# PSUM bank hand-over between the tensor engine and its readers in a software-pipelined window-attention and convolution kernel

A Trainium2 kernel in raw Bass, reviewed for correctness before it was run.

## The reference

~~~python
import numpy as np
import jax
import jax.numpy as jnp
def _softmax(x, axis=-1):
    return jax.nn.softmax(x, axis=axis)
def _gelu(x):
    return jax.nn.gelu(x, approximate=True)
def _silu(x):
    return jax.nn.silu(x)
def _sigmoid(x):
    return jax.nn.sigmoid(x)
def _layernorm(x, axis=-1, eps=1e-5):
    m = jnp.mean(x, axis=axis, keepdims=True)
    v = jnp.var(x, axis=axis, keepdims=True)
    return (x - m) / jnp.sqrt(v + eps)
def _scatter_add(tgt, idx, src, axis=0):
    return tgt.at[idx].add(src)
def _segment_sum(src, seg, n):
    return jax.ops.segment_sum(src, seg, n)
kernel_name = 'mk_conv_seq_d2_conv_nhwc96_e85510'
def setup_inputs(seed: int = 0):
    np.random.seed(seed)
    _w = jnp.asarray
    def _rec_inputs():
        import jax
        import jax.numpy as jnp
        _gk = jax.random.key(seed)
        x = -0.000357 + 1 * jax.random.normal(jax.random.fold_in(_gk, 1), (16, 112, 112, 96), jnp.float32)
        return x
    x = _rec_inputs()
    def _L0_conv_setup():
        import jax, jax.numpy as jnp
        import numpy as np
        WS = 7
        SHIFT = 3
        EPS = 0.0001
        def _layer_norm(x, g, b):
            mu = x.mean(-1, keepdims=True)
            var = ((x - mu) ** 2).mean(-1, keepdims=True)
            return (x - mu) / jnp.sqrt(var + EPS) * g + b
        def _relative_position_index(ws):
            coords = np.stack(np.meshgrid(np.arange(ws), np.arange(ws), indexing='ij'))
            cf = coords.reshape(2, -1)
            rel = cf[:, :, None] - cf[:, None, :]
            rel = rel.transpose(1, 2, 0)
            rel[:, :, 0] += ws - 1
            rel[:, :, 1] += ws - 1
            rel[:, :, 0] *= 2 * ws - 1
            return rel.sum(-1)
        def _attn_mask(H, W, ws, shift):
            img = np.zeros((H, W), dtype=np.int32)
            cnt = 0
            for hs in (slice(0, -ws), slice(-ws, -shift), slice(-shift, None)):
                for vs in (slice(0, -ws), slice(-ws, -shift), slice(-shift, None)):
                    img[hs, vs] = cnt
                    cnt += 1
            m = img.reshape(H // ws, ws, W // ws, ws).transpose(0, 2, 1, 3).reshape(-1, ws * ws)
            mask = np.where(m[:, :, None] != m[:, None, :], -100.0, 0.0).astype(np.float32)
            return mask
        key = jax.random.key(seed)
        ks = jax.random.split(key, 8)
        B, H, W, C = (16, 112, 112, 96)
        nH, hidden = (3, 4 * C)
        table = (2 * WS - 1) ** 2
        s = 0.02
        return {'x': jax.random.normal(ks[0], (B, H, W, C), jnp.float32), 'qkv_w': jax.random.normal(ks[1], (C, 3 * C), jnp.float32) * s, 'qkv_b': jnp.zeros((3 * C,), jnp.float32), 'proj_w': jax.random.normal(ks[2], (C, C), jnp.float32) * s, 'proj_b': jnp.zeros((C,), jnp.float32), 'rel_bias': jax.random.normal(ks[3], (table, nH), jnp.float32) * s, 'ln1_g': jnp.ones((C,), jnp.float32), 'ln1_b': jnp.zeros((C,), jnp.float32), 'ln2_g': jnp.ones((C,), jnp.float32), 'ln2_b': jnp.zeros((C,), jnp.float32), 'fc1_w': jax.random.normal(ks[4], (C, hidden), jnp.float32) * s, 'fc1_b': jnp.zeros((hidden,), jnp.float32), 'fc2_w': jax.random.normal(ks[5], (hidden, C), jnp.float32) * s, 'fc2_b': jnp.zeros((C,), jnp.float32)}
    _L0_conv_all = _L0_conv_setup()
    _L0_conv_in = {k: v for k, v in _L0_conv_all.items() if k in ('qkv_w', 'qkv_b', 'proj_w', 'proj_b', 'rel_bias', 'ln1_g', 'ln1_b', 'ln2_g', 'ln2_b', 'fc1_w', 'fc1_b', 'fc2_w', 'fc2_b', )}
    del _L0_conv_all
    def _L1_conv_setup():
        import jax, jax.numpy as jnp
        import numpy as np
        from jax import lax
        BN_EPS = 0.001
        DN = ('NHWC', 'HWIO', 'NHWC')
        key = jax.random.key(seed)
        ks = jax.random.split(key, 8)
        B, H, W, C = (16, 224, 224, 96)
        K = 3
        x = jax.random.normal(ks[0], (B, H, W, C), dtype=jnp.float32)
        dw_kernel = jax.random.normal(ks[1], (K, K, 1, C), dtype=jnp.float32) * 0.1
        dw_bias = jnp.zeros((C,), dtype=jnp.float32)
        pw_kernel = jax.random.normal(ks[2], (1, 1, C, C), dtype=jnp.float32) * 0.1
        pw_bias = jnp.zeros((C,), dtype=jnp.float32)
        gamma = jax.random.uniform(ks[3], (C,), dtype=jnp.float32, minval=0.5, maxval=1.5)
        beta = jax.random.normal(ks[4], (C,), dtype=jnp.float32) * 0.1
        moving_mean = jax.random.normal(ks[5], (C,), dtype=jnp.float32) * 0.1
        moving_var = jax.random.uniform(ks[6], (C,), dtype=jnp.float32, minval=0.5, maxval=1.5)
        return {'x': x, 'dw_kernel': dw_kernel, 'dw_bias': dw_bias, 'pw_kernel': pw_kernel, 'pw_bias': pw_bias, 'gamma': gamma, 'beta': beta, 'moving_mean': moving_mean, 'moving_var': moving_var}
    _L1_conv_all = _L1_conv_setup()
    _L1_conv_in = {k: v for k, v in _L1_conv_all.items() if k in ('dw_kernel', 'dw_bias', 'pw_kernel', 'pw_bias', 'gamma', 'beta', 'moving_mean', 'moving_var', )}
    del _L1_conv_all
    return {
        "x": x,
        "L0_conv_qkv_w": _L0_conv_in["qkv_w"],
        "L0_conv_qkv_b": _L0_conv_in["qkv_b"],
        "L0_conv_proj_w": _L0_conv_in["proj_w"],
        "L0_conv_proj_b": _L0_conv_in["proj_b"],
        "L0_conv_rel_bias": _L0_conv_in["rel_bias"],
        "L0_conv_ln1_g": _L0_conv_in["ln1_g"],
        "L0_conv_ln1_b": _L0_conv_in["ln1_b"],
        "L0_conv_ln2_g": _L0_conv_in["ln2_g"],
        "L0_conv_ln2_b": _L0_conv_in["ln2_b"],
        "L0_conv_fc1_w": _L0_conv_in["fc1_w"],
        "L0_conv_fc1_b": _L0_conv_in["fc1_b"],
        "L0_conv_fc2_w": _L0_conv_in["fc2_w"],
        "L0_conv_fc2_b": _L0_conv_in["fc2_b"],
        "L1_conv_dw_kernel": _L1_conv_in["dw_kernel"],
        "L1_conv_dw_bias": _L1_conv_in["dw_bias"],
        "L1_conv_pw_kernel": _L1_conv_in["pw_kernel"],
        "L1_conv_pw_bias": _L1_conv_in["pw_bias"],
        "L1_conv_gamma": _L1_conv_in["gamma"],
        "L1_conv_beta": _L1_conv_in["beta"],
        "L1_conv_moving_mean": _L1_conv_in["moving_mean"],
        "L1_conv_moving_var": _L1_conv_in["moving_var"],
    }
def reference(x, L0_conv_qkv_w, L0_conv_qkv_b, L0_conv_proj_w, L0_conv_proj_b, L0_conv_rel_bias, L0_conv_ln1_g, L0_conv_ln1_b, L0_conv_ln2_g, L0_conv_ln2_b, L0_conv_fc1_w, L0_conv_fc1_b, L0_conv_fc2_w, L0_conv_fc2_b, L1_conv_dw_kernel, L1_conv_dw_bias, L1_conv_pw_kernel, L1_conv_pw_bias, L1_conv_gamma, L1_conv_beta, L1_conv_moving_mean, L1_conv_moving_var):
    import jax
    import jax.numpy as jnp
    def _L0_conv_ref(x, qkv_w, qkv_b, proj_w, proj_b, rel_bias, ln1_g, ln1_b, ln2_g, ln2_b, fc1_w, fc1_b, fc2_w, fc2_b):
        import jax, jax.numpy as jnp
        import numpy as np
        WS = 7
        SHIFT = 3
        EPS = 0.0001
        def _layer_norm(x, g, b):
            mu = x.mean(-1, keepdims=True)
            var = ((x - mu) ** 2).mean(-1, keepdims=True)
            return (x - mu) / jnp.sqrt(var + EPS) * g + b
        def _relative_position_index(ws):
            coords = np.stack(np.meshgrid(np.arange(ws), np.arange(ws), indexing='ij'))
            cf = coords.reshape(2, -1)
            rel = cf[:, :, None] - cf[:, None, :]
            rel = rel.transpose(1, 2, 0)
            rel[:, :, 0] += ws - 1
            rel[:, :, 1] += ws - 1
            rel[:, :, 0] *= 2 * ws - 1
            return rel.sum(-1)
        def _attn_mask(H, W, ws, shift):
            img = np.zeros((H, W), dtype=np.int32)
            cnt = 0
            for hs in (slice(0, -ws), slice(-ws, -shift), slice(-shift, None)):
                for vs in (slice(0, -ws), slice(-ws, -shift), slice(-shift, None)):
                    img[hs, vs] = cnt
                    cnt += 1
            m = img.reshape(H // ws, ws, W // ws, ws).transpose(0, 2, 1, 3).reshape(-1, ws * ws)
            mask = np.where(m[:, :, None] != m[:, None, :], -100.0, 0.0).astype(np.float32)
            return mask
        B, H, W, C = x.shape
        nH = rel_bias.shape[-1]
        hd = C // nH
        N = WS * WS
        nW = H // WS * (W // WS)
        scale = hd ** (-0.5)
        shortcut = x
        xn = _layer_norm(x, ln1_g, ln1_b)
        xs = jnp.roll(xn, shift=(-SHIFT, -SHIFT), axis=(1, 2))
        wins = xs.reshape(B, H // WS, WS, W // WS, WS, C)
        wins = wins.transpose(0, 1, 3, 2, 4, 5).reshape(-1, N, C)
        qkv = wins @ qkv_w + qkv_b
        qkv = qkv.reshape(-1, N, 3, nH, hd).transpose(2, 0, 3, 1, 4)
        q, k, v = (qkv[0] * scale, qkv[1], qkv[2])
        attn = jnp.einsum('whnd,whmd->whnm', q, k)
        ridx = _relative_position_index(WS)
        bias = rel_bias[jnp.asarray(ridx.reshape(-1))].reshape(N, N, nH).transpose(2, 0, 1)
        attn = attn + bias[None]
        mask = jnp.asarray(_attn_mask(H, W, WS, SHIFT))
        attn = attn.reshape(B, nW, nH, N, N) + mask[None, :, None]
        attn = jax.nn.softmax(attn, axis=-1).reshape(-1, nH, N, N)
        out = jnp.einsum('whnm,whmd->whnd', attn, v)
        out = out.transpose(0, 2, 1, 3).reshape(-1, N, C)
        out = out @ proj_w + proj_b
        out = out.reshape(B, H // WS, W // WS, WS, WS, C)
        out = out.transpose(0, 1, 3, 2, 4, 5).reshape(B, H, W, C)
        out = jnp.roll(out, shift=(SHIFT, SHIFT), axis=(1, 2))
        x = shortcut + out
        y = _layer_norm(x, ln2_g, ln2_b)
        y = jax.nn.gelu(y @ fc1_w + fc1_b)
        y = y @ fc2_w + fc2_b
        return x + y
    def _L1_conv_ref(x, dw_kernel, dw_bias, pw_kernel, pw_bias, gamma, beta, moving_mean, moving_var):
        import jax, jax.numpy as jnp
        import numpy as np
        from jax import lax
        BN_EPS = 0.001
        DN = ('NHWC', 'HWIO', 'NHWC')
        C = x.shape[-1]
        stride = 1
        y = jax.nn.relu(x)
        y = lax.conv_general_dilated(y, dw_kernel, window_strides=(stride, stride), padding='SAME', dimension_numbers=DN, feature_group_count=C)
        y = y + dw_bias
        y = lax.conv_general_dilated(y, pw_kernel, window_strides=(1, 1), padding='SAME', dimension_numbers=DN)
        y = y + pw_bias
        inv = gamma * lax.rsqrt(moving_var + BN_EPS)
        y = y * inv + (beta - moving_mean * inv)
        return y
    def _gn(v, G=32, eps=1e-5):
        B_, H_, W_, C_ = v.shape
        g = v.reshape(B_, H_, W_, G, C_ // G)
        m = jnp.mean(g, axis=(1, 2, 4), keepdims=True)
        s = jnp.var(g, axis=(1, 2, 4), keepdims=True)
        return ((g - m) / jnp.sqrt(s + eps)).reshape(v.shape)
    def _ln_c(v, eps=1e-6):
        m = jnp.mean(v, axis=-1, keepdims=True)
        s = jnp.var(v, axis=-1, keepdims=True)
        return (v - m) / jnp.sqrt(s + eps)
    def _ln_t(v, eps=1e-5):
        m = jnp.mean(v, axis=-1, keepdims=True)
        s = jnp.var(v, axis=-1, keepdims=True)
        return (v - m) / jnp.sqrt(s + eps)
    def _to_tokens(v):
        B_, H_, W_, C_ = v.shape
        return v.reshape(B_, H_ * W_, C_)
    def _from_tokens(t, like):
        return t.reshape(like.shape)
    x = _L0_conv_ref(x, L0_conv_qkv_w, L0_conv_qkv_b, L0_conv_proj_w, L0_conv_proj_b, L0_conv_rel_bias, L0_conv_ln1_g, L0_conv_ln1_b, L0_conv_ln2_g, L0_conv_ln2_b, L0_conv_fc1_w, L0_conv_fc1_b, L0_conv_fc2_w, L0_conv_fc2_b)
    x = _L1_conv_ref(x, L1_conv_dw_kernel, L1_conv_dw_bias, L1_conv_pw_kernel, L1_conv_pw_bias, L1_conv_gamma, L1_conv_beta, L1_conv_moving_mean, L1_conv_moving_var)
    return x
_drawn_inputs = setup_inputs
def setup_inputs(seed=0):
    import zlib
    import numpy as np
    out = dict(_drawn_inputs(seed))
    spreads = {'L0_conv_qkv_b': (0.0, 0.589),
     'L0_conv_proj_b': (0.0, 0.1),
     'L0_conv_ln1_g': (1.0, 0.6),
     'L0_conv_ln1_b': (0.0, 0.8),
     'L0_conv_ln2_g': (1.0, 0.6),
     'L0_conv_ln2_b': (0.0, 2.0),
     'L0_conv_fc1_b': (0.0, 0.483),
     'L0_conv_fc2_b': (0.0, 0.1),
     'L1_conv_dw_bias': (0.0, 0.1),
     'L1_conv_pw_bias': (0.0, 0.1)}
    factors = {'L0_conv_qkv_w': 8.0, 'L0_conv_proj_w': 3.779, 'L0_conv_rel_bias': 8.0}
    for name, (base, spread) in spreads.items():
        noise = np.random.default_rng([zlib.crc32(name.encode()), seed]).standard_normal(out[name].shape)
        drawn = base * np.exp(spread * noise) if base else spread * noise
        out[name] = jnp.asarray(drawn.astype(out[name].dtype))
    for name, factor in factors.items():
        out[name] = (out[name] * factor).astype(out[name].dtype)
    return out
~~~

## The kernel before

This version failed with a data race:

~~~text
PsumBankConflict: PSUM bank conflict (core 0): PE WRITE(bank6) and the earlier DVE READ(bank6) both use PSUM bank 6, partitions 0-31, and nothing orders them: the earlier instruction is DVE instruction #72 and engine PE is only synchronized with DVE instructions through #71. Two engines may not access one 2048-byte PSUM bank within the same 32-partition quadrant at the same time, reads included and whether or not their bytes overlap (here partitions 0-127 on DVE and 0-48 on PE): the bank is one single-ported RAM per partition and the hardware does not arbitrate. On trn2 the NEFF runs to completion and NRT reports TRAINIUM_NC_ERROR_TYPE_PSUM_COLLISION (NRT_EXEC_COMPLETED_WITH_ERR, code 1004), a colliding read can return corrupted data and a colliding Activation or DVE write is mostly dropped; measured for every pairing of a PE write, an Activation read or write and a DVE read or write in one block, clean across quadrants and across banks. Order the two with a semaphore wait, or put them on different banks. (neuron-cc's scheduler fences such pairs, in a pass concourse does not run; Tile serializes the accesses to each PSUM bank.)
Prior Instruction I-81689 : DVE TensorCopy wait:S[v_psum]>=1 out=[dt.float32@vw_set:[[1536, 128], [1, 384]]] in=[dt.float32@bank6_set:[[512, 128], [1, 384]]]  update:S[v_ready]++1
[cut]
~~~

Parts that the change does not touch are left out, as marked.

~~~python
from contextlib import ExitStack
import numpy as np
import concourse.bass as bass
from concourse import mybir
ALU = mybir.AluOpType
ACT = mybir.ActivationFunctionType
F32 = mybir.dt.float32
AX_X = mybir.AxisListType.X
WS, SHIFT = 7, 3
NT = WS * WS
HW, C, HEADS = 112, 96, 3
HD = C // HEADS
NWIN = HW // WS
TOK = WS * HW
PT_ = WS * NWIN
HALF = TOK // 2
HID = 4 * C
MC = HID // 128
PAIRS = NWIN // 2
PAIR = 64 + NT
SLOTS = HEADS * PAIRS
QUADS = PAIRS // 2
HALVES = ((0, 4), (4, 3))
SCALE = float(HD) ** -0.5
PACKED = ((("q", 1), ("q", 2), ("q", 0), ("k", 0)), (("q", 0), ("k", 0), ("q", 1), ("q", 2)))
HEAD_OF = ((1, 0), (2, 2), (0, 1))
ROWS_OF = ((0, 0), (1, 3), (2, 2))
APART = 2
LN_EPS, BN_EPS = 1e-4, 1e-3
MASKED = -100.0
MAP_W = HW + 2
AREA = 10
AREAS = 6
TOP_ROWS, LOW_ROWS = 5, 2
ACT_NORM = HALVES[0][1]
BIAS_LOADS = NT + 1
UNROLL = 4
def swin_conv_kernel(nc, x, qkv_w, qkv_b, proj_w, proj_b, rel_bias_rt, ln1_g, ln1_b, ln2_g, ln2_b,
                     fc1_w, fc1_b, fc2_w, fc2_b, dw_kernel, dw_bias, pw_kernel, pw_bias, gamma, beta,
                     moving_mean, moving_var, eye, rolled_eye, mask, head_blocks, out):
    B = x.shape[0]
    NS = B * NWIN
# ... lines 43 to 65 left out
    with ExitStack() as ctx:
        def sb(name, *shape):
            return ctx.enter_context(nc.sbuf_tensor(name, list(shape), F32))
        def sem(name):
            return ctx.enter_context(nc.semaphore(name))
# ... lines 71 to 107 left out
        ln = [{name: sb(f"{name}{i}", PT_, *shape) for name, shape in
               (("stats", (WS, 6)), ("sum", (WS,)), ("diff", (WS,)), ("dev", (WS,)), ("between", (WS,)),
                ("within", (WS,)), ("minus_mean", (WS,)), ("var_eps", (WS,)), ("rstd", (WS,)),
                ("offset", (WS,)))} for i in (1, 2)]
        bank = [ctx.enter_context(nc.psum_tensor(f"bank{i}", [128, 512], F32)) for i in range(8)]
        const_loaded, rows_loaded = sem("const_loaded"), sem("rows_loaded")
        bias_loaded, row_moved = sem("bias_loaded"), sem("row_moved")
        pool_cleared, dve_set, pe_set, pool_set = sem("pool_cleared"), sem("dve_set"), sem("pe_set"), sem("pool_set")
        dve_cleared, row_step = sem("dve_cleared"), sem("row_step")
        x_loaded = [sem(f"x_loaded{i}") for i in range(4)]
        out_stored = [sem(f"out_stored{i}") for i in range(2)]
        xt_psum, q_psum, k_psum, v_psum = sem("xt_psum"), sem("q_psum"), sem("k_psum"), sem("v_psum")
        s_psum, pt_psum, o_psum, proj_psum = sem("s_psum"), sem("pt_psum"), sem("o_psum"), sem("proj_psum")
        x1t_psum, h_psum, y_psum = sem("x1t_psum"), sem("h_psum"), sem("y_psum")
        pw_psum = sem("pw_psum")
        xt_ready, q_ready, k_copied, exp_done = sem("xt_ready"), sem("q_ready"), sem("k_copied"), sem("exp_done")
        k0_moved, half_scored = sem("k0_moved"), sem("half_scored")
        pt_ready, o_ready, x1t_ready = sem("pt_ready"), sem("o_ready"), sem("x1t_ready")
        h_ready, ymap_ready, out_ready = sem("h_ready"), sem("ymap_ready"), sem("out_ready")
        xn_ready, x1n_ready = sem("xn_ready"), sem("x1n_ready")
        s_biased, max_ready, sum_done, rec_ready = sem("s_biased"), sem("max_ready"), sem("sum_done"), sem("rec_ready")
        v_ready, x1_ready = sem("v_ready"), sem("x1_ready")
        stats_done = [sem("stats1_done"), sem("stats2_done")]
        parts_done = [sem("parts1_done"), sem("parts2_done")]
        halves_done = [sem("halves1_done"), sem("halves2_done")]
        ln_ready = [sem("ln1_ready"), sem("ln2_ready")]
        tap_done = sem("tap_done")
        shifted, p_ready = sem("shifted"), sem("p_ready")
        rstd_done = [sem("rstd1_done"), sem("rstd2_done")]
        scale_ready = [sem("scale1_ready"), sem("scale2_ready")]
        xn_rest, x1n_rest = sem("xn_rest"), sem("x1n_rest")
        bias0 = hT[:, 0, 0:HEADS * NT]
        maskt = hT[:, 1, 0:4 * NT].rearrange("p (a b m) -> p a b m", a=2, b=2)
        pw_raw = hT[0:C, 2, 0:C]
        qkv_raw = hT[0:C, 2, C:4 * C]
        proj_row = hT[0:1, 2, 4 * C:5 * C]
        w1_raw = x1T[:, 0:HID]
        rows = x1[0:1, 0].rearrange("p j f -> p (j f)")
        proj_b_row, pw_b_row, beta_row, mean_row = (
            rows[:, i * C:(i + 1) * C] for i in range(4))
        scratch = x1n[0:1].rearrange("p j f -> p (j f)")
        row_a, row_b, pw_row = (scratch[:, i * C:(i + 1) * C] for i in range(3))
        ones, bn_diag = xn[0:C, 0], xn[0:C, 1]
        var_eps, inv_std, bn_factor = (xn[0:C, 2, i:i + 1] for i in range(3))
        block = ctx.enter_context(nc.Block())
        @block.sync
        def _(sp):
            const = [
                (ident[:], eye), (roll[:], rolled_eye), (maskt, mask),
                (qkv_raw, qkv_w), (wproj[0:C], proj_w), (w1_raw, fc1_w),
                (w2[:], fc2_w.rearrange("(m p) n -> p m n", p=128)),
                (pw_raw, pw_kernel.rearrange("a b i o -> (a b i) o")),
                (taps[:], dw_kernel),
                (bqkv_raw[0:C, 3], qkv_b),
                (bfc1[:], fc1_b),
            ] + [(cols[:, i:i + 1], v.rearrange("(f u) -> f u", u=1))
                 for i, v in enumerate((ln1_g, ln1_b, ln2_g, ln2_b, fc2_b, dw_bias, gamma, moving_var))]
            for u in range(2):
                for g, (kind, h) in enumerate(PACKED[u]):
                    const.append((bqkv_raw[g * HD:(g + 1) * HD, u], qkv_b[h * HD:(h + 1) * HD]))
                const.append((bqkv_raw[64 * u:64 * u + 64, 2], qkv_b[HD:C]))
            for dst, src in const:
                sp.dma_start(dst, src).then_inc(const_loaded, 16)
            for dst, src in ((proj_b_row, proj_b), (pw_b_row, pw_bias), (beta_row, beta),
                             (mean_row, moving_mean)):
                sp.dma_start(dst, src.rearrange("(u f) -> u f", u=1)).then_inc(rows_loaded, 16)
            def load(t, phase):
                s = t + 4
                if not has(s):
                    return
                slot = phase
                wait(sp, x1_ready, nth(t, 2, 1))
                image, k = s // NWIN, s % NWIN
                first = (image * HW + k * WS + SHIFT) * NWIN
                wrapped = (image * HW + (k + 1) % NWIN * WS) * NWIN
                top = (WS - SHIFT) * NWIN
                dst = x_in[:, slot].rearrange("p j f -> p (j f)")
                sp.dma_start(dst[0:top], x_chunks[first:first + top]).then_inc(x_loaded[slot], 16)
                sp.dma_start(dst[top:PT_], x_chunks[wrapped:wrapped + PT_ - top]).then_inc(x_loaded[slot], 16)
            def store(t, phase):
                i = t - 4
                if not has(i):
                    return
                slot = phase % 2
                wait(sp, out_ready, nth(i, 2, 1))
                image, k = i // NWIN, (i + 1) % NWIN
                top = image * HW + k * WS + 2
                low = image * HW + (k + 1) % NWIN * WS
                for row, at, n in ((top, 0, TOP_ROWS), (low, TOP_ROWS, LOW_ROWS)):
                    sp.dma_start(out_rows[row:row + n].rearrange("r w f -> w r f"),
                                 o_tile[:, slot, at:at + n]).then_inc(out_stored[slot], 16)
            def move_keys(t):
                if not has(t + 1):
                    return
                for u, (a, b) in enumerate(((96, 64), (32, 0))):
                    wait(sp, q_ready, nth(t + 1, 2, u))
                    sp.dma_start(k0[b:b + HD, :], qk[a:a + HD, u * HALF:(u + 1) * HALF]).then_inc(k0_moved, 16)
            def step(t, phase):
                move_keys(t)
                store(t, phase)
                load(t, phase)
            load(-4, 0)
            load(-3, 1)
            load(-2, 2)
            sp.wait_ge(dve_set, 6)
            sp.dma_start(wproj[C:C + 1], proj_row).then_inc(row_moved, 16)
            sp.wait_ge(dve_set, 11)
            sp.dma_start(wpw[C:C + 1], pw_row).then_inc(row_moved, 16)
            sp.wait_ge(pool_cleared, 1)
            side = 2 * WS - 1
            for jx in range(WS):
                for ry in range(WS):
                    n = jx * WS + ry
                    src = rel_bias_rt[:, WS - 1 - jx:side - jx, WS - 1 - ry:side - ry]
                    sp.dma_start(bias0[n:n + 1], src).then_inc(bias_loaded, 16)
            sp.wait_ge(bias_loaded, 16 * NT)
            sp.dma_start(bias0[64:64 + NT], bias0[0:NT]).then_inc(bias_loaded, 16)
            sp.wait_ge(dve_cleared, 2)
            steps(sp, step, first=-1)
            stores = [(NS + 1) // 2, NS // 2]
            sp.wait_ge(out_stored[1], 32 * stores[0])
            sp.wait_ge(out_stored[0], 32 * stores[1])
        @block.tensor
        def _(pe):
            pe.wait_ge(dve_cleared, 1)
            pe.wait_ge(const_loaded, 16 * 29)
            pe.wait_ge(rows_loaded, 16 * 4)
            for u in range(2):
                for g, (kind, h) in enumerate(PACKED[u]):
                    at = (0 if kind == "q" else C) + h * HD
                    pe.matmul(bank[0][g * HD:(g + 1) * HD, u:u + 1], qkv_raw[:, at:at + HD], cols[:, 1:2],
                              start=True, stop=True)
                pe.matmul(bank[0][64 * u:64 * u + 64, 2:3], qkv_raw[:, C + HD:2 * C], cols[:, 1:2],
                          start=True, stop=True)
            pe.matmul(bank[0][0:C, 3:4], qkv_raw[:, 2 * C:], cols[:, 1:2], start=True, stop=True)
            for m in range(MC):
                pe.matmul(bank[1][:, m:m + 1], w1_raw[:, m * 128:(m + 1) * 128], cols[:, 3:4], start=True, stop=True)
            pe.matmul(bank[2][0:1, 0:C], cols[:, 5:6], pw_raw, start=True, stop=True).then_inc(pe_set, 1)
            pe.wait_ge(dve_set, 3)
            pe.matmul(bank[3][0:1, 0:C], bqkv[0:C, 3:4], wproj[0:C], start=True, stop=True).then_inc(pe_set, 1)
            pe.wait_ge(dve_set, 10)
            pe.matmul(bank[4][0:C, 0:C], ones, bn_diag, start=True, stop=True).then_inc(pe_set, 1)
            pe.wait_ge(dve_set, 12)
            pe.wait_ge(row_moved, 32)
            pe.wait_ge(pool_cleared, 2)
            pe.wait_ge(dve_cleared, 2)
            def scores(t):
                if not has(t):
                    return
                wait(pe, q_ready, nth(t, 2, 1))
                wait(pe, k_copied, nth(t, 1, 0))
                wait(pe, k0_moved, 32 * (t + 1))
                wait(pe, o_ready, nth(t - 1, 1, 0))
                wait(pe, h_ready, nth(t - 2, 6, 5))
                if t < 2:
                    wait(pe, xt_ready, nth(t + 1, 2, 1))
                def score(g, w):
                    u = w // PAIRS
                    r = ROWS_OF[g][u]
                    rows = slice(r * HD, (r + 1) * HD)
                    at = slice(w % PAIRS * NT, (w % PAIRS + 1) * NT)
                    side, p = w % 2, w // 2
                    return pe.matmul(bank[g][64 * side:64 * side + NT, p * NT:(p + 1) * NT],
                                     qk[rows, w * NT:(w + 1) * NT], (k0 if HEAD_OF[g][u] == 0 else k12)[rows, at],
                                     start=True, stop=True)
                for w in range(APART):
                    score(1, w)
                for w in range(PAIRS):
                    score(0, w)
                    score(2, w)
                    if w + APART < PAIRS:
                        mm = score(1, w + APART)
                    if w + APART == PAIRS - 1:
                        mm.then_inc(half_scored, 1)
                for w in range(PAIRS, NWIN):
                    score(0, w)
                    score(2, w)
                    if w - APART == PAIRS:
                        wait(pe, half_scored, nth(t, 1, 0))
                    if w - APART >= PAIRS:
                        score(1, w - APART)
                for w in range(NWIN - APART, NWIN):
                    mm = score(1, w)
                mm.then_inc(s_psum, 1)
            def queries_keys(t):
                if not has(t + 1):
                    return
                wait(pe, xt_ready, nth(t + 1, 2, 1))
                for u in range(2):
                    wait(pe, ymap_ready, nth(t - 2, 2, u))
                    pe.matmul(bank[3 + u][:, 0:HALF], wqk[:, u, :], xT[:, u * HALF:(u + 1) * HALF],
                              start=True, stop=True).then_inc(q_psum, 1)
                for u in range(2):
                    mm = pe.matmul(bank[5][64 * u:64 * u + 64, 0:HALF], wk12[:], xT[:, u * HALF:(u + 1) * HALF],
                                   start=True, stop=True)
                mm.then_inc(k_psum, 1)
            def values(t, i):
                if not has(t + 1):
                    return
                wait(pe, x1_ready, nth(t - 1, 2, i))
                for q in range(2 * i, 2 * i + 2):
                    for side in range(2):
                        for odd in range(2):
                            w = 4 * q + 2 * odd + side
                            at = (2 * (q % 2) + side) * C
                            mm = pe.matmul(bank[6 + i][64 * odd:64 * odd + NT, at:at + C],
                                           xT[:, w * NT:(w + 1) * NT], wv[:], start=True, stop=True)
                mm.then_inc(v_psum, 1)
            def turn_x1(t):
                if not has(t - 1):
                    return
                wait(pe, x1n_rest, nth(t - 1, 1, 0))
                for i, (js, b) in enumerate(((range(4, 7), 2), (range(0, 4), 5))):
                    if i == 0:
                        wait(pe, s_biased, nth(t, 3, 2))
                        if not has(t):
                            wait(pe, h_ready, nth(t - 2, 6, 5))
                    else:
                        wait(pe, x1n_ready, nth(t - 1, 1, 0))
                        wait(pe, k_copied, nth(t + 1, 1, 0))
                    for a, j in enumerate(js):
                        mm = pe.transpose(bank[b][0:C, a * PT_:(a + 1) * PT_], x1n[:, j, :], ident[0:PT_, 0:PT_])
                    mm.then_inc(x1t_psum, 1)
            def hidden(t, half):
                if not has(t - 1):
                    return
                for i in range(MC * half, MC * (half + 1)):
                    m = i % MC
                    first, n = ((0, 4), (4, 3))[half]
                    if m == 0:
                        wait(pe, x1t_ready, nth(t - 1, 2, 1 - half))
                    if i == 0:
                        wait(pe, xt_ready, nth(t + 2, 2, 1))
                    elif i == 1:
                        wait(pe, x1t_ready, nth(t - 1, 2, 0))
                    elif i > 2:
                        wait(pe, h_ready, nth(t - 1, 6, i - 3))
                    pe.matmul(bank[(1, 2, 5)[m]][:, 0:n * PT_], w1[:, m * 128:(m + 1) * 128],
                              x1T[:, first * PT_:(first + n) * PT_], start=True, stop=True).then_inc(h_psum, 1)
            def second_layer(t, half):
                if not has(t - 1):
                    return
                first, n = ((0, 4), (4, 3))[half]
                b = (3, 4)[half]
                if half == 0:
                    wait(pe, pt_ready, nth(t, 3, 2))
                else:
                    wait(pe, o_ready, nth(t, 1, 0))
                wait(pe, out_ready, nth(t - 4, 2, half))
                for a in range(n):
                    pe.matmul(bank[b][0:C, a * PT_:(a + 1) * PT_], x1[:, (t - 1) % 2, first + a, :], ident[0:PT_, 0:PT_],
                              is_transpose=True, start=(a == 0), stop=False)
                for m in range(MC):
                    wait(pe, h_ready, nth(t - 1, 6, 3 * half + m))
                    mm = pe.matmul(bank[b][0:C, 0:n * PT_], w2[:, m, :], hT[:, m, first * PT_:(first + n) * PT_],
                                   start=False, stop=(m == MC - 1))
                mm.then_inc(y_psum, 1)
            prob_flat = prob[0:PAIR].rearrange("p a m -> p (a m)")
            def turn_probs(t, h):
                wait(pe, p_ready, nth(t, 3, h))
                if h < 2:
                    wait(pe, v_ready, nth(t + 1, 2, h))
                    if not has(t + 1):
                        wait(pe, x1_ready, nth(t - 1, 2, h))
                else:
                    wait(pe, out_ready, nth(t - 4, 2, 0))
                    if not has(t - 4):
                        wait(pe, q_ready, nth(t + 1, 2, 0))
                for q in range(QUADS):
                    mm = pe.transpose(bank[(6, 7, 3)[h]][0:PAIR, q * PAIR:(q + 1) * PAIR],
                                      prob_flat[:, (h * PAIRS + 2 * q) * 64:][:, 0:PAIR],
                                      ident[0:PAIR, 0:PAIR])
                mm.then_inc(pt_psum, 1)
            def weigh_values(t, phase, g):
                if g == 0:
                    wait(pe, v_ready, nth(t, 2, 1))
                    wait(pe, xt_ready, nth(t + 2, 2, 0))
                    wait(pe, out_ready, nth(t - 4, 2, 1))
                    if not has(t - 4):
                        wait(pe, q_ready, nth(t + 1, 2, 1))
                wait(pe, pt_ready, nth(t, 3, g))
                for q in range(QUADS):
                    for side in range(2):
                        for odd in range(2):
                            rows = slice(64 * odd, 64 * odd + NT)
                            at = (2 * q + side) * NT
                            h = HEAD_OF[g][q // 2]
                            mm = pe.matmul(bank[(4, 0)[odd]][h * HD:(h + 1) * HD, at:at + NT],
                                           vw[rows, phase % 2, q, side, h * HD:(h + 1) * HD],
                                           probT[rows, g, q, 64 * side:64 * side + NT], start=True, stop=True)
                if g == HEADS - 1:
                    mm.then_inc(o_psum, 1)
            def turn_x(t):
                if not has(t + 2):
                    return
                wait(pe, xn_ready, nth(t + 2, 1, 0))
                wait(pe, xn_rest, nth(t + 2, 1, 0))
                for i, (js, perm, b) in enumerate(((range(3, 7), ident[0:PT_, 0:PT_], 0), (range(0, 3), roll[:], 1))):
                    wait(pe, s_biased, nth(t, 3, i))
                    if t < 0:
                        wait(pe, xt_ready, nth(t + 1, 2, i))
                    for a, j in enumerate(js):
                        mm = pe.transpose(bank[b][0:C, a * PT_:(a + 1) * PT_], xn[:, j, :], perm)
                    mm.then_inc(xt_psum, 1)
            def pointwise(t, phase, i):
                if not has(t - 4):
                    return
                first, n = HALVES[i]
                if i == 0:
                    wait(pe, tap_done, nth(t - 4, 9, 8))
                wait(pe, q_ready, nth(t + 1, 2, i))
                if not has(t + 1):
                    wait(pe, ymap_ready, nth(t - 2, 2, i))
                for a in range(n):
                    mm = pe.matmul(bank[3 + i][0:HW, a * C:(a + 1) * C], acc[:, phase % 2, first + a, :], wpw[:],
                                   start=True, stop=True)
                mm.then_inc(pw_psum, 1)
            def project(t):
                if not has(t):
                    return
                wait(pe, o_ready, nth(t, 1, 0))
                for i, (first, n, b) in enumerate(((0, 4, 6), (4, 3, 7))):
                    for a in range(n):
                        j = first + a
                        col = j - SHIFT if j >= SHIFT else j - SHIFT + WS
                        mm = pe.matmul(bank[b][0:PT_, a * C:(a + 1) * C],
                                       attnT[:, col * WS:(col + 1) * WS, :], wproj[:],
                                       start=True, stop=True)
                    mm.then_inc(proj_psum, 1)
            def step(t, phase):
                scores(t)
                queries_keys(t)
                values(t, 0)
                values(t, 1)
                pointwise(t, phase, 0)
                pointwise(t, phase, 1)
                turn_x(t)
                turn_x1(t)
                if has(t):
                    for h in range(HEADS):
                        turn_probs(t, h)
                    for h in range(HEADS):
                        weigh_values(t, phase, h)
                hidden(t, 0)
                project(t)
                hidden(t, 1)
                second_layer(t, 0)
                second_layer(t, 1)
            steps(pe, step)
        @block.scalar
        def _(act):
            act.wait_ge(dve_set, 12)
            act.wait_ge(pool_cleared, 2)
            act.wait_ge(dve_cleared, 2)
            def exps(t, g):
                if not has(t):
                    return
                wait(act, shifted, nth(t, 3, g))
                p = prob[:, g * PAIRS:(g + 1) * PAIRS, 0:NT]
                act.activation(p, p, ACT.Exp).then_inc(exp_done, 1)
            def queries(t):
                if not has(t + 1):
                    return
                wait(act, s_psum, nth(t, 1, 0))
                for u in range(2):
                    wait(act, q_psum, nth(t + 1, 2, u))
                    act.activation(qk[:, u * HALF:(u + 1) * HALF], bank[3 + u][:, 0:HALF], ACT.Identity,
                                   bias=bqkv[:, u:u + 1]).then_inc(q_ready, 1)
            def keys(t):
                if not has(t + 1):
                    return
                wait(act, s_psum, nth(t, 1, 0))
                wait(act, k_psum, nth(t + 1, 1, 0))
                act.activation(k12[:], bank[5][:, 0:HALF], ACT.Identity, bias=bqkv[:, 2:3]).then_inc(k_copied, 1)
            def outputs(t, phase, i):
                if not has(t - 4):
                    return
                slot = phase % 2
                first, n = HALVES[i]
                if i == 0:
                    wait(act, out_stored[slot], 32 * ((t - 4) // 2))
                wait(act, pw_psum, nth(t - 4, 2, i))
                act.copy(o_tile[:, slot, first:first + n],
                         bank[3 + i][0:HW, 0:n * C].rearrange("p (r f) -> p r f", r=n)).then_inc(out_ready, 1)
            def normalise(which, s, dst, src, ready):
                b = ln[which]
                wait(act, scale_ready[which], nth(s, 1, 0))
                for j in range(ACT_NORM):
                    last = act.activation(dst[:, j], src[:, j], ACT.Identity, bias=b["offset"][:, j:j + 1],
                                          scale=b["rstd"][:, j:j + 1])
                last.then_inc(ready, 1)
            def x1_turned(t):
                if not has(t - 1):
                    return
                wait(act, h_psum, nth(t - 2, 6, 5))
                for i, (first, n, b) in enumerate(((4, 3, 2), (0, 4, 5))):
                    wait(act, x1t_psum, nth(t - 1, 2, i))
                    act.copy(x1T[:, first * PT_:(first + n) * PT_], bank[b][0:C, 0:n * PT_]).then_inc(x1t_ready, 1)
            def gelus(t):
                if not has(t - 1):
                    return
# ... lines 509 to 596 left out
        def _(dve):
# ... lines 598 to 709 left out
            def values(t, phase, i):
# ... lines 711 to 714 left out
                dve.tensor_copy(vw[:, (phase + 1) % 2, 2 * i:2 * i + 2].rearrange("p q s f -> p (q s f)"),
                                bank[6 + i][:, 0:4 * C]).then_inc(v_ready, 1)
            def norm_stats(which, s, src, eps):
                b = ln[which]
# ... lines 719 to 829 left out
_F = "float32"
_BLOCK = "L0_conv_"
_CONV = "L1_conv_"
_INS = ([_BLOCK + n for n in ("qkv_w", "qkv_b", "proj_w", "proj_b", "rel_bias", "ln1_g", "ln1_b", "ln2_g", "ln2_b",
# ... lines 834 to 860 left out
def kernel(**inputs):
# ... lines 862 to 865 left out
    def give(name, a):
        a = np.ascontiguousarray(a)
        arrays[name] = a
        args.append(nc.dram_tensor(name, a.shape, mybir.dt.from_np(a.dtype), kind="ExternalInput").ap())
# ... lines 870 to 885 left out
    args.append(nc.dram_tensor("out_0", shape, F32, kind="ExternalOutput").ap())
# ... lines 887 to 890 left out
~~~

## The change

The kernel runs 256 window rows through a hand-synchronised pipeline in which eight PSUM banks are shared by many stages. The value projection writes banks 6 and 7. It normally waits on `x1_ready` of the previous row, because the output projection was the last user of those banks. Row 0 has no earlier output projection, so the change makes that trip wait on `v_ready`. The Vector copy of the preceding value projection is then finished before its bank is written again.

~~~diff
--- before.py
+++ after.py
@@ -304,8 +304,10 @@
             def values(t, i):
                 if not has(t + 1):
                     return
                 wait(pe, x1_ready, nth(t - 1, 2, i))
+                if t == 0:
+                    wait(pe, v_ready, nth(t, 2, i))
                 for q in range(2 * i, 2 * i + 2):
                     for side in range(2):
                         for odd in range(2):
                             w = 4 * q + 2 * odd + side
~~~

## The check

The check is the build for the chip, then a run in the instruction-level simulator with its race detector on. The run must end, and the outputs must be finite and agree with the reference within bounds. The ways it can end:

A. it passes
B. a data race: two accesses to the same memory (SBUF, PSUM or DRAM) that nothing orders, a PSUM bank conflict among them
C. a semaphore race: a wait that different increments can meet, or an increment or clear that is not ordered with a wait and can change what the wait sees
D. deadlock or hang: instructions wait on each other for ever, whether the build finds the cycle, the simulator stops, or the run times out
E. NaN or inf turns up in an output or on the way
F. wrong values: finite, but they differ from the reference by more than the check allows
G. a read of memory that was never written or still holds another tile's data, or an access out of bounds
H. the build refuses the kernel: no space, an operand or instruction that the hardware rules do not allow, or a check of the builder such as low-precision accumulation
I. the chip stops the program with an error

## The review, before the run

**The changed wait.** `values(-1, i)` writes bank 6+i. The DVE copies it out and raises `v_ready` to 1 and then 2. At t=0, `wait(pe, x1_ready, nth(t - 1, 2, i))` refers to row -1 and does nothing.

The new line gives `nth(0, 2, i)` = i+1, which is exactly the increment of the copy named in the report. Both i are covered. `v_ready` has one visible writer and only grows.

**Deadlock.** PE issued `values(-1, 0)` and `values(-1, 1)` one step earlier. The DVE copies need only `v_psum` 1 and 2, and nothing visible makes them need PE's step 0. This looks safe.

**Banks 6 and 7 at t≥1.** `project(t-1)` is the last writer, and `x1_ready` of t-1 covers its reader. `turn_probs` waits on `v_ready` of t+1, or on `x1_ready` of t-1 in the last row. `project` follows `pt_ready`. Safe.

**Banks 0, 1 and 2.**
- `scores` waits on `o_ready`, on `h_ready` of t-2, and on `xt_ready` for t<2.
- `turn_x` waits on `s_biased`.
- `hidden` waits on `xt_ready`, `x1t_ready` and `h_ready`.
- The last rows are handled by `if not has(t): wait(pe, h_ready, ...)`. Safe.

**Bank 5.** The `k_copied`, `x1t_ready` and `h_ready` waits close every hand-over. Safe.

**SBUF reuse.**
- `vw` alternates slots, and `v_psum` of the next write follows the previous `weigh_values` in PE order.
- `xT` is rewritten after `xt_psum`, which PE issues after its last `xT` reads.
- `qk` and `k0` are guarded by `s_psum` and `k0_moved` at 32·(t+1). Safe.

**Banks 3 and 4 in the steady state.** `pointwise(t)` waits on `q_ready` of t+1. That is an ACT increment for the bank's previous contents. Later, `turn_probs`, `weigh_values` and `second_layer` wait on `out_ready` of t-4. Safe.

**Banks 3 and 4 at the tail, with NS=256.** `pointwise` runs while `has(t - 4)`, so up to t=259.
- t=255 to 257: `q_ready` of t+1 no longer exists. The fallback `wait(pe, ymap_ready, nth(t - 2, 2, i))` covers `second_layer(t-1)`, the last user of the bank. Good.
- t=258: `second_layer(257)` did not run, because `has(256)` is false. The last user of bank 3+i is therefore `pointwise(257, i)`. Its reader is ACT's `act.copy(o_tile..., bank[3 + i]...)`, which signals `out_ready` for row 253.
- At t=258, `q_ready` of row 259 and `ymap_ready` of row 256 are both void. The only live wait is `tap_done` of row 254.
- Between the two pointwise calls PE executes no other wait. `turn_x1`, `hidden`, `project` and `second_layer` are all skipped at t=257.
- t=259 repeats the pattern against `out_ready` of row 254.

No visible wait on `out_ready` of t-5 orders PE's write after ACT's read. Both cover partitions 0–111. The Trainium skill's PSUM page says a matmul write and a ScalarE read on one bank and quadrant are not arbitrated.

The pair is safe only if the elided tap code puts ACT's `outputs` copy itself, or an ACT instruction after `outputs`, into the `tap_done` chain, for example a first tap on ACT. Taps on DVE or GpSimd would need `ymap_ready` and a free `acc` slot. Neither carries ACT's later copy.

The earlier run stopped at t=0, so it says nothing about this tail.

**Numerics, shapes and limits.** The change adds only a wait, so layouts, dtypes and values stay as they were. Accumulation in `second_layer` starts once per bank, on the first transpose.

**Least trusted place:** `pointwise` at t=258 and 259, where the bank's previous user is the previous `pointwise` itself. The elided tap code is the main reason to doubt this conclusion.

Chances: A 0.39, B 0.52, C 0.02, D 0.02, E 0.01, F 0.02, G 0.01, H 0.005, I 0.005.

Forecast: B.

## The result

The version failed with a data race.

~~~text
PsumBankConflict: PSUM bank conflict (core 0): PE WRITE(bank3) and the earlier Activation READ(bank3) both use PSUM bank 3, partitions 0-31, and nothing orders them: the earlier instruction is Activation instruction #10523 and engine PE is only synchronized with Activation instructions through #10522. Two engines may not access one 2048-byte PSUM bank within the same 32-partition quadrant at the same time, reads included and whether or not their bytes overlap (here partitions 0-111 on Activation and 0-111 on PE): the bank is one single-ported RAM per partition and the hardware does not arbitrate. On trn2 the NEFF runs to completion and NRT reports TRAINIUM_NC_ERROR_TYPE_PSUM_COLLISION (NRT_EXEC_COMPLETED_WITH_ERR, code 1004), a colliding read can return corrupted data and a colliding Activation or DVE write is mostly dropped; measured for every pairing of a PE write, an Activation read or write and a DVE read or write in one block, clean across quadrants and across banks. Order the two with a semaphore wait, or put them on different banks. (neuron-cc's scheduler fences such pairs, in a pass concourse does not run; Tile serializes the accesses to each PSUM bank.)
Prior Instruction I-81579 : ACT TensorCopy wait:S[pw_psum]>=507 out=[dt.float32@o_tile_set+672:[[1344, 112], [1, 384]]] in=[dt.float32@bank3_set:[[512, 112], [1, 384]]]  update:S[out_ready]++1
Current Instruction I-60815 :  PE Matmult wait:S[ymap_ready]>=512 out=[dt.float32@bank3_set:[[512, 112], [1, 96]]] in=[dt.float32@wpw_set:[[96, 97], [1, 96]], dt.float32@acc_set:[[1568, 97], [1, 112]]] start_tensor_calc=True stop_tensor_calc=True tile_size=(128, 128) tile_position=(0, 0) 
~~~

## The repair

A later version passed the same check. Against the failing version:

~~~diff
--- before.py
+++ after.py
@@ -414,18 +414,19 @@
             def pointwise(t, phase, i):
                 if not has(t - 4):
                     return
                 first, n = HALVES[i]
                 if i == 0:
                     wait(pe, tap_done, nth(t - 4, 9, 8))
                 wait(pe, q_ready, nth(t + 1, 2, i))
                 if not has(t + 1):
                     wait(pe, ymap_ready, nth(t - 2, 2, i))
+                    wait(pe, out_ready, nth(t - 5, 2, i))
                 for a in range(n):
                     mm = pe.matmul(bank[3 + i][0:HW, a * C:(a + 1) * C], acc[:, phase % 2, first + a, :], wpw[:],
                                    start=True, stop=True)
                 mm.then_inc(pw_psum, 1)
             def project(t):
                 if not has(t):
                     return
                 wait(pe, o_ready, nth(t, 1, 0))
                 for i, (first, n, b) in enumerate(((0, 4, 6), (4, 3, 7))):
~~~

## Why

**The fault.** In the drain rows, `pointwise` overwrites PSUM bank 3 while nothing shows that ACT has finished reading what the previous `pointwise` left there. The changed `values` lines play no part in it, and `pointwise` itself was not edited.

**Which trip.** The definitions of `nth` and `wait` are left out. The count below takes `nth(s, n, k)` as s·n + k + 1 for a row that exists, and NS as 16·16 = 256.

- The ACT read waits for `pw_psum` ≥ 507 = 2·253 + 0 + 1. It is therefore `outputs` for row 253, half 0, at t = 257. Its destination offset of 672 = 7·96 is the second `o_tile` slot, which fits an odd t.
- The PE write goes to bank 3, so it is half 0. Its `acc` operand starts at offset 0, so it is the first matmul of an even phase. That fits t = 258, row 254.

**Why nothing orders them.** While the pipeline is full, the guard stands later in the trip: `turn_probs` (bank 3) and `weigh_values` (bank 4) wait on `out_ready` of row t - 4 before they write, and `second_layer` repeats it with `wait(pe, out_ready, nth(t - 4, 2, half))`. At t = 256 `second_layer` is the one of the three that still runs. The next trip's `pointwise` then needs only the reader of what came after: `q_ready`, or `ymap_ready` once `queries_keys` has ended.

At t = 257 `second_layer` returns at `if not has(t - 1)`, because row 256 does not exist. `scores`, `queries_keys`, `values`, `turn_x`, `turn_x1`, `hidden` and `project` return too, and the probability stages are skipped. PE goes straight from `pointwise(257, ...)` to `pointwise(258, 0)`.

That call has three waits.

- `tap_done` for row 254 concerns the input of the matmul.
- `q_ready` would refer to row 259, which does not exist.
- `ymap_ready` would refer to row 256. The tool prints this wait as ≥ 512 = 2·256. That is the total for all real rows, and `pointwise(257, 1)` had already required it.

None of these carries ACT's copy #10523. PE is known to be past ACT #10522 only, so the checker reports the pair. Both accesses cover partitions 0–111 of one bank.

**The change under review.** The bank 6 conflict with DVE instruction #72 is gone from the report. The added `v_ready` wait at t = 0 answered it, and the run then reached the next fault, near the end of the kernel.

**The repair.** One line was added under `if not has(t + 1):`

`wait(pe, out_ready, nth(t - 5, 2, i))`

At t = 258 it requires `out_ready` ≥ 507 and 508, and at t = 259 it requires 509 and 510. Each count is raised by the ACT copy that empties bank 3 + i of the previous `pointwise`. The wait thus names the actual reader and cures the hazard for both banks.

It adds no cycle in the visible code. The awaited copy waits for the previous trip's `pw_psum` increments, which precede the new wait in PE order, and for a free `o_tile` slot; what ACT issues before it lies in lines left out. The later version passed.

At t = 255, 256 and 257 the new wait repeats the count that `second_layer` of the preceding trip already required, so it changes nothing there.

**Not settled.** The run stopped at the first conflict. That bank 4 at t = 258 is exposed in the same way follows from the visible waits; that both banks at t = 259 are too depends also on the left-out tap code. Neither was run. By which chain PE knew of ACT #10522 lies in lines left out.

## On a chip

Yes, if the two accesses overlap in time: the Trainium skill's PSUM page says a TensorE write and a ScalarE read on one bank and quadrant are not arbitrated, so the read can return wrong data and the run ends with status 1004. The copied data are output rows, so the damage would land in the result. Whether the tap work before the second `pointwise` would in practice keep the two apart is not shown.

## The review in hindsight

The review was right in letter, place and trip. The deciding step was to follow banks 3 and 4 past the last row: "`second_layer(257)` did not run, because `has(256)` is false. The last user of bank 3+i is therefore `pointwise(257, i)`." It then listed every remaining wait and found that none named `out_ready` of the previous trip. The tool reported exactly that pair, with `pw_psum` at 507 for row 253.

It also named something that could have made the pair safe, an ACT instruction after `outputs` inside the left-out tap chain, and kept 0.39 on a pass for that reason.

One detail was off. It called `ymap_ready` of row 256 "void", while the tool shows a wait for `ymap_ready` ≥ 512 on the matmul. The definitions that decide this are left out, and the conclusion stands either way. That value was already required at t = 257 and says nothing of ACT's later copy.

## What to carry to other kernels

In a hand-synchronised pipeline, list for each PSUM bank the last writer and its reader separately for the fill rows, the full pipeline and the drain rows, because a stage that returns early takes its waits with it. When a wait's row lies past the end, find which remaining wait names the bank's real previous reader. A fix for a conflict in the first trips says nothing about the last ones, since the checker stops at the first conflict it meets.
